# A change to a kernel

A Trainium2 kernel in raw Bass. Each change is traced through the code before it is run; then its result is given, and at the end why.

## The inputs

The reference program's inputs, by name, type and shape:

~~~text
x: float32 [8, 256, 256]
ctx_1024: float32 [8, 77, 256]
L0_xattn_Wq: float32 [256, 256]
L0_xattn_Wk: float32 [256, 256]
L0_xattn_Wv: float32 [256, 256]
L0_xattn_gate: float32 [1, 16, 1, 1]
L0_xattn_ln_g: float32 [256]
L0_xattn_ln_b: float32 [256]
L0_xattn_Wp: float32 [256, 256]
L0_xattn_bp: float32 [256]
L0_ffn_ln1_weight: float32 [256]
L0_ffn_ln1_bias: float32 [256]
L0_ffn_ln2_weight: float32 [256]
L0_ffn_ln2_bias: float32 [256]
L0_ffn_qkv_weight: float32 [384, 256]
L0_ffn_proj_weight: float32 [256, 256]
L0_ffn_router_weight: float32 [16, 256]
L0_ffn_moe_w1: float32 [16, 512, 256]
L0_ffn_moe_w2: float32 [16, 256, 512]
~~~

## The kernel

This version passes the check below. Parts that the changes do not touch are left out, as marked.

~~~python
from contextlib import ExitStack
import numpy as np
import concourse.bass as bass
import concourse.mybir as mybir
F32 = mybir.dt.float32
F16 = mybir.dt.float16
BF16 = mybir.dt.bfloat16
U32 = mybir.dt.uint32
ALU = mybir.AluOpType
ACT = mybir.ActivationFunctionType
AX = mybir.AxisListType
P = 128
B, N, DIM = 8, 256, 256
HALVES = N // P
CTX = 77
H, HD = 16, 16
KV_H = 4
REP = H // KV_H
# ... lines 19 to 21 left out
NT = B * N // P
E, TOP, FFN = 16, 2, 512
CAP = -(-B * N * TOP * 5 // (E * 4))
TRASH = E * CAP
EPS = 1e-5
SCALE = HD ** -0.5
QKV = (H + 2 * KV_H) * HD
PAIRS = H // 2
GROUP = 8
PARTS = 4
STACK = PARTS * HD
ROWS = STACK + 2
VW = HD + 1
# ... lines 35 to 41 left out
def wait(eng, semaphore, value):
    if not isinstance(value, int) or value > 0:
        eng.wait_ge(semaphore, value)
def hold(eng, held, semaphore, value):
    eng.wait_ge(semaphore, value)
    eng.sem_inc(held, 1)
class Own:
    def __init__(self, eng, semaphore, base):
        self.eng, self.semaphore, self.base, self.n = eng, semaphore, base, 0
    def step(self, instruction):
        instruction.then_inc(self.semaphore, 1)
        self.n += 1
    def settle(self):
        self.eng.wait_ge(self.semaphore, self.base + self.n)
def heads(ap):
    return ap.rearrange("p (h d) -> p h d", d=HD)
def cross_attention(nc, sb, sem, s):
    ps = s.ps
    xn = sb("xn", [P, HALVES, DIM])
# ... lines 61 to 63 left out
    qs = [sb(f"qs{i}", [ROWS, H, N], F16) for i in range(2)]
    ks = [sb(f"ks{i}", [ROWS, H, KEYS], F16) for i in range(2)]
    vh = [sb(f"vh{i}", [P, 3, H, VW], F16) for i in range(2)]
    vl = [sb(f"vl{i}", [P, 3, H, VW], F16) for i in range(2)]
    v0f = sb("v0f", [CTX, DIM])
    tv0 = [sb(f"tv0{i}", [P, DIM]) for i in range(2)]
    nmx = sb("nmx", [P, HALVES, H], F16)
# ... lines 71 to 74 left out
    rs = sb("rs", [P, HALVES, H])
    o32 = sb("o32", [P, HALVES, DIM])
    ob = sb("ob", [P, HALVES, DIM], BF16)
    z = sb("z", [P, HALVES, DIM])
# ... lines 79 to 101 left out
    with nc.Block() as block:
        @block.sync
        def _(sp):
            s.stacks = list(zip(qs, ks))
            s.load_constants(sp)
            def stack(dst, src, g, rows):
                for r in rows:
                    sp.dma_start(dst[r * HD:(r + 1) * HD, g * GROUP:(g + 1) * GROUP, :],
                                 src[:, g, :]).then_inc(stacked, 16)
# ... lines 111 to 144 left out
        def _(pool):
# ... lines 146 to 159 left out
            def add_bias(b):
                pool.wait_ge(xn_done, b + 1)
                for t in range(HALVES):
                    i = pool.tensor_tensor(s.x1[:, HALVES * b + t, :], s.x1[:, HALVES * b + t, :],
                                           s.bp_sb[:], ALU.add)
                i.then_inc(bias_added, 1)
            def hi(b, p):
# ... lines 167 to 170 left out
                pool.tensor_scalar(ph[p % 2][:, 0:2, :], pf[p % 2][:, 0:2, :], 1.0, 0.0, ALU.mult,
                                   ALU.add).then_inc(p_hi, 1)
                hold(pool, held_pool, exped, 3 * t + 3)
                pool.tensor_scalar(ph[p % 2][0:CTX_SOFT, 2, :], pf[p % 2][0:CTX_SOFT, 2, :], 1.0, 0.0,
                                   ALU.mult, ALU.add).then_inc(p_hi, 1)
                pool.wait_ge(p_hi, 2 * t + 2)
                pool.tensor_tensor(pl[p % 2][0:CTX_SOFT, 2, :], pf[p % 2][0:CTX_SOFT, 2, :],
                                   ph[p % 2][0:CTX_SOFT, 2, :], ALU.subtract).then_inc(ctx_lo, 1)
# ... lines 179 to 199 left out
        def _(pe):
            def transposes(src, bank):
                for f in range(2):
                    for t in range(HALVES):
                        i = pe.transpose(ps[:, bank, f * N + t * P:f * N + (t + 1) * P],
                                         src[:, t, f * P:(f + 1) * P], s.id32[:])
# ... lines 206 to 229 left out
            def project_v(a, c):
# ... lines 231 to 234 left out
                for n in range(2):
                    for f in range(2):
                        i = pe.matmul(ps[:, 7, n * DIM:(n + 1) * DIM], xct[:, f, n * P:(n + 1) * P],
                                      s.wv_sb[:, f, :], start=f == 0, stop=f == 1)
                i.then_inc(v_ps, 1)
            def project_ctx_v(a):
                pe.wait_ge(v_lo, 2 * a + 1)
                for f in range(2):
                    i = pe.matmul(ps[0:CTX, 7, 0:DIM], xct[:, f, N:KEYS], s.wv_sb[:, f, :],
                                  start=f == 0, stop=f == 1)
                i.then_inc(v_ps, 1)
            def spread_v0(a):
                pe.wait_ge(v0_done, a + 1)
                pe.wait_ge(v_lo, 2 * a + 2)
                pe.matmul(ps[:, 7, 0:DIM], s.ctx0_sb[:], v0f[:], start=True, stop=True).then_inc(v0_ps, 1)
# ... lines 250 to 288 left out
            def values(b, par, p, e):
# ... lines 290 to 296 left out
                for q in range(HALVES):
                    n = 0
                    for left, right in ((ph, vh), (ph, vl), (pl, vh)):
                        for c in range(3):
                            k = P if c < 2 else CTX_SOFT
                            slab, at = (e, c * N) if c < 2 else (2, e * N)
                            i = pe.matmul(ps[:, 5 + q, h * VW:(h + 1) * VW],
                                          left[p % 2][0:k, slab, at + q * P:at + (q + 1) * P],
                                          right[par][0:k, c, h, :], start=n == 0, stop=n == 8)
# ... lines 306 to 315 left out
            def project_out(c):
                pe.wait_ge(zt_done, 2 * c + 2)
                for t in range(HALVES):
                    for f in range(2):
                        i = pe.matmul(ps[:, 7, t * DIM:(t + 1) * DIM], zt[:, f, t * P:(t + 1) * P],
# ... lines 321 to 336 left out
            def iteration(b, a, c, par):
                odd = 1 - par
                for p in range(PAIRS):
# ... lines 340 to 347 left out
                    def value(e):
                        if p == 0 and c is not None:
                            values(c, odd, PAIRS - 1, e)
                        elif p > 0 and b is not None:
                            values(b, par, p - 1, e)
# ... lines 353 to 406 left out
        def _(act):
            def copy(dst, src):
                return act.activation(dst, src, ACT.Copy)
# ... lines 410 to 420 left out
            def split_v(a, par):
                act.wait_ge(v_ps, 2 * a + 1)
                copy(vh[par][:, 0:2, :, 0:HD],
                     ps[:, 7, :].rearrange("p (c h d) -> p c h d", c=2, h=H)).then_inc(v_hi, 1)
            def split_ctx_v(a, par):
                act.wait_ge(v_ps, 2 * a + 2)
                copy(v0f[:], ps[0:CTX, 7, 0:DIM]).then_inc(v0_done, 1)
                copy(vh[par][0:CTX, 2, :, 0:HD], heads(ps[0:CTX, 7, 0:DIM])).then_inc(v_hi, 1)
# ... lines 429 to 432 left out
            def exponentials(b, p):
                t = PAIRS * b + p
                if not (isinstance(b, int) and t < 2):
                    act.wait_ge(p_lo, t - 1)
                    act.wait_ge(ctx_lo, t - 1)
                for e in range(2):
                    act.wait_ge(scores, 3 * t + e + 1)
                    act.activation(pf[p % 2][:, e, :], ps[:, e, :], ACT.Exp, scale=SCALE).then_inc(exped, 1)
                act.wait_ge(scores, 3 * t + 3)
                act.activation(pf[p % 2][0:CTX_SOFT, 2, :], ps[0:CTX_SOFT, 2, :], ACT.Exp,
                               scale=SCALE).then_inc(exped, 1)
            def affine(dst, gain, bias, done):
                for f in range(2):
                    act.activation(dst[:, f, :], ps[:, 7, f * N:(f + 1) * N], ACT.Identity,
                                   bias=bias[:, f:f + 1], scale=gain[:, f:f + 1]).then_inc(done, 1)
# ... lines 448 to 458 left out
            def store_qkv(c, t):
                act.wait_ge(qkv_ps, 2 * c + t + 1)
                copy(s.qkv[:, HALVES * c + t, :], ps[:, 7, 0:QKV]).then_inc(qkv_done, 1)
            def iteration(b, a, c, par):
                odd = 1 - par
                for p in range(PAIRS):
# ... lines 465 to 473 left out
                    if b is not None:
                        exponentials(b, p)
# ... lines 476 to 494 left out
            copy(s.id16[:], s.id32[:]).then_inc(s.id16_done, 1)
# ... lines 496 to 505 left out
        def _(dve):
            C_STEPS = 15
            def moments(own, src, bn, mv, ve, ready):
                for t in range(HALVES):
                    own.step(dve.bn_stats(bn[:, t, :], src(t)))
                hold(dve, held_dve, own.semaphore, own.base + own.n)
                for t in range(HALVES):
                    own.step(dve.bn_aggr(mv[:, t, :], bn[:, t, :]))
                own.settle()
                dve.tensor_scalar(ve[:], mv[:, :, 1], EPS, None, ALU.add).then_inc(ready, 1)
            def center(dst, src, mv, rstd):
                for t in range(HALVES):
                    i = dve.tensor_scalar(dst(t), src(t), mv[:, t, 0:1], rstd[:, t:t + 1], ALU.subtract,
                                          ALU.mult)
# ... lines 520 to 524 left out
            def norm_x(own, first, last):
                for t in range(first, last):
                    own.step(dve.bn_stats(bn_a[:, t, :], s.x1[:, t, :]))
                own.settle()
                for t in range(first, last):
                    own.step(dve.bn_aggr(mv_a[:, t, :], bn_a[:, t, :]))
                own.settle()
                dve.tensor_scalar(ve_a[:, first:last], mv_a[:, first:last, 1], EPS, None,
                                  ALU.add).then_inc(var_a, 1)
            def center_x(a):
                for t in range(HALVES):
                    n = HALVES * a + t
                    i = dve.tensor_scalar(xn[:, t, :], s.x1[:, n, :], mv_a[:, n, 0:1], rstd_a[:, n, :],
                                          ALU.subtract, ALU.mult)
                i.then_inc(xn_done, 1)
            def split_q(a):
                dve.wait_ge(q_hi, a + 1)
                dve.tensor_tensor(ql[:], ps[:, 7, :].rearrange("p (g n) -> p g n", g=2), qh[:],
                                  ALU.subtract).then_inc(q_lo, 1)
            def split_k(a, g):
                dve.wait_ge(k_hi, 2 * a + g + 1)
                dve.tensor_tensor(kl[:, g, :], ps[:, 7, 0:KEYS], kh[:, g, :],
                                  ALU.subtract).then_inc(k_lo, 1)
            def split_v(a, par):
                dve.wait_ge(v_hi, 2 * a + 1)
                dve.tensor_tensor(vl[par][:, 0:2, :, 0:HD],
                                  ps[:, 7, :].rearrange("p (c h d) -> p c h d", c=2, h=H),
                                  vh[par][:, 0:2, :, 0:HD], ALU.subtract).then_inc(v_lo, 1)
            def split_ctx_v(a, par):
                dve.wait_ge(v_hi, 2 * a + 2)
                dve.tensor_tensor(vl[par][0:CTX, 2, :, 0:HD], heads(ps[0:CTX, 7, 0:DIM]),
                                  vh[par][0:CTX, 2, :, 0:HD], ALU.subtract).then_inc(v_lo, 1)
            def gate_v0(a, par):
                dve.wait_ge(v0_ps, a + 1)
                dve.tensor_tensor(heads(tv0[par][:]), heads(ps[:, 7, 0:DIM]),
                                  s.tgate[:].unsqueeze(2).to_broadcast([P, H, HD]),
                                  ALU.mult).then_inc(tv0_done, 1)
            def max_unit(a, u):
                p, t = u // HALVES, u % HALVES
                dve.wait_ge(max_ps, UNITS * a + u + 1)
                dve.tensor_reduce(nmx[:, t, 2 * p:2 * p + 2], ps[:, 3:5, 0:SOFT], AX.X, ALU.max,
                                  negate=True).then_inc(max_done, 1)
            def lo(b, p):
                t = PAIRS * b + p
                dve.wait_ge(p_hi, 2 * t + 1)
                dve.tensor_tensor(pl[p % 2][:, 0:2, :], pf[p % 2][:, 0:2, :], ph[p % 2][:, 0:2, :],
                                  ALU.subtract).then_inc(p_lo, 1)
            def attended(own, c, par):
                dve.wait_ge(pv, PAIRS * c + PAIRS)
                out = ps[:, 5:7, 0:H * VW].rearrange("p q (h w) -> p q h w", w=VW)
                own.step(dve.reciprocal(rs[:], out[:, :, :, HD]))
                own.settle()
                for t in range(HALVES):
                    i = dve.tensor_tensor(heads(o32[:, t, :]), out[:, t, :, 0:HD],
                                          rs[:, t, :].unsqueeze(2).to_broadcast([P, H, HD]), ALU.mult)
                i.then_inc(pv_read, 1)
                dve.wait_ge(pv_read, c + 1)
                own.step(dve.tensor_tensor(ob[:], o32[:], tv0[par][:].unsqueeze(1).to_broadcast(
                    [P, HALVES, DIM]), ALU.add))
# ... lines 584 to 588 left out
            def residual(own, c):
                dve.wait_ge(wp_ps, c + 1)
                dve.wait_ge(bias_added, c + 1)
                for t in range(HALVES):
                    i = dve.tensor_tensor(s.x1[:, HALVES * c + t, :], ps[:, 7, t * DIM:(t + 1) * DIM],
                                          s.x1[:, HALVES * c + t, :], ALU.add)
                i.then_inc(wp_read, 1)
                hold(dve, held_dve, wp_read, c + 1)
                moments(own, rows(s.x1, c), bn_c, mv_c, ve_c, var_c)
            def second_norm(own, c):
                dve.wait_ge(rstd_c_done, 3 * c + 2)
                own.step(center(rows(s.hid, c), rows(s.x1, c), mv_c, rstd_c))
                hold(dve, held_dve, own_c, own.base + own.n)
                moments(own, rows(s.hid, c), bn_c, mv_c, ve_c, var_c)
            def center_second(c):
                dve.wait_ge(rstd_c_done, 3 * c + 3)
                center(part(z), rows(s.hid, c), mv_c, rstd_c).then_inc(y_done, 1)
# ... lines 606 to 650 left out
                        if p == 5:
                            center_second(c)
                    unit()
                    assert not units
                if own is not None:
                    assert own.n == C_STEPS, own.n
            own = Own(dve, own_a, 0)
            dve.wait_ge(s.x_in[0], 16)
            norm_x(own, 0, HALVES)
            dve.wait_ge(s.x_in[1], 16)
            norm_x(own, HALVES, NT)
            dve.wait_ge(rstd_a_done, 1)
            iteration(None, 0, None, 1)
            dve.wait_ge(rstd_a_done, 2)
            iteration(0, 1, None, 0)
            with dve.Fori(0, (B - 2) // 2) as i:
                for odd in (0, 1):
                    n = 2 * i + 1 + odd
                    iteration(n, n + 1, n - 1, 1 - odd)
            iteration(B - 1, None, B - 2, 1)
# ... lines 671 to 714 stand in the diff
            for half in range(HALVES):
# ... lines 716 to 837 stand in the diff
                    for f in range(2):
# ... lines 839 to 856 stand in the diff
    probs = sb("probs", [P, NT, E])
    best = sb("best", [P, NT, 8])
    which = sb("which", [P, NT, 8], U32)
    whichf = sb("whichf", [P, NT, TOP])
    hot = [sb(f"hot{k}", [P, NT, E]) for k in range(TOP)]
    both = sb("both", [P, NT, E])
    earlier = sb("earlier", [P, NT, E])
    place = sb("place", [P, NT, E])
    tmp = [sb(f"tmp_e{k}", [P, NT, E]) for k in range(2)]
    at, base, keep, row = ([sb(f"{n}{k}", [P, NT]) for k in range(TOP)] for n in ("at", "base", "keep", "row"))
    shifted, exp_done, both_done, counted = sem("shifted_e"), sem("exp_done_e"), sem("both_done"), sem("counted")
    own_e = sem("own_e")
    def over_experts(ap):
        return ap[:].unsqueeze(2).to_broadcast([P, NT, E])
    def over_tiles(ap):
        return ap[:].unsqueeze(1).to_broadcast([P, NT, E])
    with nc.Block() as block:
        @block.scalar
        def _(act):
            act.wait_ge(shifted, 1)
            act.activation(probs[:], probs[:], ACT.Exp).then_inc(exp_done, 1)
        @block.tensor
        def _(pe):
            pe.wait_ge(both_done, 1)
            pe.matmul(ps[:, 5, 0:NT * E], s.before_sb[:, 0, :], both[:].rearrange("p t e -> p (t e)"),
                      start=True, stop=True).then_inc(counted, 1)
            pe.matmul(ps[:, 6, 0:NT * E], s.before_sb[:, 1, :], both[:].rearrange("p t e -> p (t e)"),
                      start=True, stop=True).then_inc(counted, 1)
        @block.vector
        def _(dve):
            own = Own(dve, own_e, 0)
            def do(*instructions):
                for i in instructions:
                    own.step(i)
                own.settle()
            def tiles(bank):
                return ps[:, bank, 0:NT * E].rearrange("p (t e) -> p t e", e=E)
            do(dve.tensor_reduce(mx[:], tiles(4), AX.X, ALU.max))
            dve.tensor_tensor(probs[:], tiles(4), over_experts(mx), ALU.subtract).then_inc(shifted, 1)
            dve.wait_ge(exp_done, 1)
            do(dve.tensor_reduce(tot[:], probs[:], AX.X, ALU.add))
            do(dve.reciprocal(inv[:], tot[:]))
            do(dve.tensor_tensor(probs[:], probs[:], over_experts(inv), ALU.mult))
            do(*(dve.max(best[:, t, :], probs[:, t, :]) for t in range(NT)))
            do(*(dve.max_index(which[:, t, :], best[:, t, :], probs[:, t, :]) for t in range(NT)))
            do(dve.tensor_copy(whichf[:], which[:, :, 0:TOP]))
            do(*(dve.tensor_tensor(hot[k][:], over_tiles(s.experts_sb), over_experts(whichf[:, :, k]),
                                   ALU.is_equal) for k in range(TOP)))
            dve.tensor_tensor(both[:], hot[0][:], hot[1][:], ALU.add).then_inc(both_done, 1)
            do(dve.memset(earlier[:, 0, :], 0.0))
            dve.wait_ge(counted, 2)
            for t in range(1, NT):
                do(dve.tensor_tensor(earlier[:, t, :], tiles(6)[:, t - 1, :], earlier[:, t - 1, :], ALU.add))
            do(dve.tensor_tensor(place[:], tiles(5), earlier[:], ALU.add))
            for k in range(TOP):
                do(dve.tensor_tensor(tmp[0][:], hot[k][:], place[:], ALU.mult),
                   dve.tensor_tensor(tmp[1][:], hot[k][:], over_tiles(s.base_sb), ALU.mult))
                do(dve.tensor_reduce(at[k][:], tmp[0][:], AX.X, ALU.add),
                   dve.tensor_reduce(base[k][:], tmp[1][:], AX.X, ALU.add))
                do(dve.tensor_scalar(keep[k][:], at[k][:], float(CAP), None, ALU.is_lt))
                do(dve.tensor_tensor(s.gates[k][:], best[:, :, k], keep[k][:], ALU.mult),
                   dve.tensor_tensor(row[k][:], base[k][:], at[k][:], ALU.add),
                   dve.tensor_scalar(at[k][:], at[k][:], float(CAP - 1), None, ALU.min))
                do(dve.tensor_tensor(row[k][:], row[k][:], s.trash_sb[:, k, :], ALU.subtract),
                   dve.tensor_tensor(at[k][:], at[k][:], base[k][:], ALU.add))
                do(dve.tensor_tensor(row[k][:], row[k][:], keep[k][:], ALU.mult),
                   dve.tensor_copy(s.read_rows[k][:], at[k][:]))
                do(dve.tensor_tensor(row[k][:], row[k][:], s.trash_sb[:, k, :], ALU.add))
                do(dve.tensor_copy(s.write_rows[k][:], row[k][:]))
def run_experts(nc, sb, sem, s):
    ps = s.ps
    w1r = [sb(f"w1r{i}", [P, 2, FFN]) for i in range(2)]
    w2r = [sb(f"w2r{i}", [P, FFN // P, DIM]) for i in range(2)]
    xr = [sb(f"xr{i}", [P, len(EXPERT_TILES), DIM]) for i in range(2)]
# ... lines 931 to 937 stand in the diff
    weights_in = [sem("weights_in0"), sem("weights_in1")]
    rows_in = [sem("rows_in0"), sem("rows_in1")]
    y_out = [sem("y_out0"), sem("y_out1")]
# ... lines 941 to 947 stand in the diff
    with nc.Block() as block:
        @block.sync
        def _(sp):
            def load_weights(e, par):
                sp.dma_start(w1r[par][:], s.w1[e].rearrange("(f p) n -> p f n", p=P)).then_inc(weights_in[par], 16)
                sp.dma_start(w2r[par][:], s.w2[e].rearrange("(f p) n -> p f n", p=P)).then_inc(weights_in[par], 16)
            def load_rows(e, par):
                full = s.slots_dram[0:E * CAP].rearrange("(e r) d -> e r d", e=E)[e]
                sp.dma_start(xr[par][:, 0:LAST, :], full[0:FULL].rearrange("(t p) d -> p t d", p=P)).then_inc(rows_in[par], 16)
                sp.dma_start(xr[par][0:CAP - FULL, LAST, :], full[FULL:CAP]).then_inc(rows_in[par], 16)
            def store(e, par):
                sp.wait_ge(y_done, LAST * e + e + LAST + 1)
                full = s.ffn_dram.rearrange("(e r) d -> e r d", e=E)[e]
                sp.dma_start(full[0:FULL].rearrange("(t p) d -> p t d", p=P), y[par][:, 0:LAST, :]).then_inc(y_out[par], 16)
                sp.dma_start(full[FULL:CAP], y[par][0:CAP - FULL, LAST, :]).then_inc(y_out[par], 16)
            for n in range(2):
                load_weights(n, n)
            sp.wait_ge(scattered, 16 * TOP * NT)
            sp.wait_ge(zeroed, 16 * s.N_ZERO)
            for n in range(2):
                load_rows(n, n)
            with sp.Fori(0, (E - 2) // 2) as i:
                for par in (0, 1):
                    e = 2 * i + par
                    sp.wait_ge(xt_ps, e + 1)
                    load_rows(e + 2, par)
                    store(e, par)
                    load_weights(e + 2, par)
            for e in (E - 2, E - 1):
                store(e, e % 2)
            for par in (0, 1):
                sp.wait_ge(y_out[par], 32 * E // 2)
            sp.sem_inc(ys_done, 1)
            for t in range(NT):
                sp.wait_ge(weighed, t + 1)
                sp.dma_start(s.out_rows[t], s.x1[:, t, :]).then_inc(out_done, 16)
            sp.wait_ge(out_done, 16 * NT)
        @block.gpsimd
        def _(pool):
            pool.wait_ge(zeroed, 16 * s.N_ZERO)
            for t in range(NT):
                for k in range(TOP):
# ... lines 990 to 1004 stand in the diff
                pe.wait_ge(rows_in[par], 32 * (e // 2 + 1) if isinstance(e, int) else 16 * (e - par) + 32)
                wait(pe, xt_done, 2 * e)
                for f in range(2):
                    for n, (at, m) in enumerate(EXPERT_TILES):
                        i = pe.transpose(ps[:, f, at:at + m], xr[par][0:m, n, f * P:(f + 1) * P],
                                         s.id32[0:m, 0:m])
                i.then_inc(xt_ps, 1)
            def up(e, par):
                pe.wait_ge(weights_in[par], 32 * (e // 2 + 1) if isinstance(e, int) else 16 * (e - par) + 32)
                pe.wait_ge(xt_done, 2 * e + 2)
                for j in range(F):
                    if not (isinstance(e, int) and e == 0 and j < 2):
                        pe.wait_ge(up_done, F * e + j - 1)
                    for f in range(2):
                        i = pe.matmul(ps[:, 2 + j % 2, 0:CAP], w1r[par][:, f, j * P:(j + 1) * P],
                                      xt[par][:, f, :], start=f == 0, stop=f == 1)
                    i.then_inc(up_ps, 1)
            def down(e, par):
                pe.wait_ge(up_done, F * e + F)
                for n, (at, m) in enumerate(EXPERT_TILES):
                    wait(pe, y_done, len(EXPERT_TILES) * (e - 1) + n + 1)
                    for j in range(F):
                        i = pe.matmul(ps[0:m, 4 + n, 0:DIM], act_t[par][:, j, at:at + m], w2r[par][:, j, :],
# ... lines 1028 to 1037 left out
            with pe.Fori(1, E // 2 - 1) as i:
                for par in (0, 1):
                    expert(2 * i + par, par)
            expert(E - 2, 0)
            expert(E - 1, 1, last=True)
        @block.scalar
        def _(act):
# ... lines 1045 to 1049 left out
            with act.Fori(0, E // 2) as i:
# ... lines 1051 to 1053 left out
        def _(dve):
            def copy_xt(e, par):
                dve.wait_ge(xt_ps, e + 1)
                for f in range(2):
                    dve.tensor_copy(xt[par][:, f, :], ps[:, f, 0:CAP]).then_inc(xt_done, 1)
            def copy_y(e, par):
                wait(dve, y_out[par], 32 * (e // 2) if isinstance(e, int) else 16 * (e - par))
                for n, (at, m) in enumerate(EXPERT_TILES):
                    dve.wait_ge(down_ps, len(EXPERT_TILES) * e + n + 1)
                    dve.tensor_copy(y[par][0:m, n, :], ps[0:m, 4 + n, 0:DIM]).then_inc(y_done, 1)
            def expert(e, par, last=False):
                if not last:
                    copy_xt(e + 1, 1 - par)
                copy_y(e, par)
            copy_xt(0, 0)
            expert(0, 0)
            expert(1, 1)
            with dve.Fori(1, E // 2 - 1) as i:
                for par in (0, 1):
                    expert(2 * i + par, par)
# ... lines 1074 to 1085 stand in the diff
                   trash_rows, stack_rows, out):
    with ExitStack() as whole:
        s = Shared()
        def allocator(stack):
            def sb(name, shape, dt=F32):
                return stack.enter_context(nc.sbuf_tensor(name, shape, dt))
            return sb
        def sem(name):
            return whole.enter_context(nc.semaphore(name))
        sb = allocator(whole)
        s.ps = whole.enter_context(nc.psum_tensor("ps", [P, 8, 512], F32))
        s.slots_dram = nc.dram_tensor("expert_slots", (TRASH + TOP * NT * P, DIM), F32).ap()
        s.ffn_dram = nc.dram_tensor("expert_results", (E * CAP, DIM), F32).ap()
        s.w1, s.w2 = w1, w2
        s.out_rows = out.rearrange("b (h p) d -> (b h) p d", p=P)
        s.x1 = sb("x1", [P, NT, DIM])
        s.hid = sb("hid", [P, NT, DIM])
        s.id32 = sb("id32", [P, P])
        s.minus_half = sb("minus_half", [P, NT])
        s.wproj_sb = sb("wproj_sb", [P, 2, DIM])
        s.wr_sb = sb("wr_sb", [P, 2, E])
        s.w2n_sb, s.b2n_sb = sb("w2n_sb", [P, DIM]), sb("b2n_sb", [P, DIM])
        s.before_sb = sb("before_sb", [P, 2, P])
        s.experts_sb, s.base_sb = sb("experts_sb", [P, E]), sb("base_sb", [P, E])
        s.trash_sb = sb("trash_sb", [P, TOP, NT])
        s.gates = [sb(f"gates{k}", [P, NT]) for k in range(TOP)]
        s.read_rows = [sb(f"read_rows{k}", [P, NT], U32) for k in range(TOP)]
        s.write_rows = [sb(f"write_rows{k}", [P, NT], U32) for k in range(TOP)]
# ... lines 1114 to 1118 left out
        s.qkv = sb("qkv", [P, NT, QKV])
        with ExitStack() as first:
            sb = allocator(first)
            s.zeros = sb("zeros", [P, 4 * DIM])
            s.id16 = sb("id16", [P, P], F16)
            s.wq_sb, s.wk_sb, s.wv_sb, s.wp_sb = (
                sb(n, [P, 2, DIM]) for n in ("wq_sb", "wk_sb", "wv_sb", "wp_sb"))
            s.wqkv_sb = sb("wqkv_sb", [P, 2, QKV])
            s.g_sb, s.b_sb, s.g1_sb, s.b1_sb = (sb(n, [P, 2]) for n in ("g_sb", "b_sb", "g1_sb", "b1_sb"))
            s.bp_sb = sb("bp_sb", [P, DIM])
            s.gate_sb, s.tgate = sb("gate_sb", [P, H]), sb("tgate", [P, H])
            s.ctx0_sb = sb("ctx0_sb", [CTX, P])
            s.ctx_sb = sb("ctx_sb", [P, B, 2, CTX])
            first_ones = [(s.id32, ident), (s.wq_sb, wq), (s.ctx_sb, ctx_t)]
# ... lines 1133 to 1136 left out
            late = [(s.wproj_sb, wproj), (s.wr_sb, wrouter), (s.w2n_sb, ln2_w.partition_broadcast(P)),
                    (s.b2n_sb, ln2_b.partition_broadcast(P)), (s.before_sb, before),
# ... lines 1139 to 1143 left out
            s.N_ZERO = E * CAP // (4 * P)
            def load_constants(sp):
                sp.dma_start(s.x1[:, 0:2, :], x_tiles[:, 0:2, :]).then_inc(s.x_in[0], 16)
                for dst, src in first_ones:
                    sp.dma_start(dst[:], src).then_inc(s.first_in, 16)
                sp.dma_start(s.x1[:, 2:NT, :], x_tiles[:, 2:NT, :]).then_inc(s.x_in[1], 16)
                for dst, src in early:
                    sp.dma_start(dst[:], src).then_inc(s.const_in, 16)
# ... lines 1152 to 1154 left out
                for dst, src in late:
                    sp.dma_start(dst[:], src).then_inc(s.late_in, 16)
            def clear_slots(sp):
                view = s.slots_dram[0:E * CAP].rearrange("(n p r) d -> n p (r d)", p=P, r=4)
# ... lines 1159 to 1164 left out
        s.ln2 = whole.enter_context(nc.sbuf_tensor("ln2", [P, NT, DIM], F32))
# ... lines 1166 to 1174 left out
def kernel(**inputs):
# ... lines 1176 to 1180 left out
    def by_head_dim(w):
        return w.reshape(DIM, 2, GROUP, HD).transpose(0, 1, 3, 2).reshape(DIM, DIM)
# ... lines 1183 to 1187 left out
    before = np.stack([np.triu(np.ones((P, P), np.float32), 1), np.ones((P, P), np.float32)], axis=1)
    trash = (TRASH + np.arange(TOP * NT * P, dtype=np.float32).reshape(TOP, NT, P)).transpose(2, 0, 1)
    arrays = {
# ... lines 1191 to 1195 left out
        "gate": a["L0_xattn_gate"].reshape(H),
# ... lines 1197 to 1212 left out
        "experts": np.arange(E, dtype=np.float32),
        "expert_base": np.arange(E, dtype=np.float32) * CAP,
        "trash_rows": trash,
        "stack_rows": np.repeat(np.array([0, 1, 1], np.float16), H * KEYS).reshape(3, H, KEYS),
# ... lines 1217 to 1219 left out
    for name in _INS:
        array = np.ascontiguousarray(arrays[name])
        feeds[f"in_{name}"] = array
        args.append(nc.dram_tensor(f"in_{name}", array.shape, mybir.dt.from_np(array.dtype),
                                   kind="ExternalInput").ap())
    args.append(nc.dram_tensor("out", (B, N, DIM), F32, kind="ExternalOutput").ap())
# ... lines 1226 to 1228 left out
~~~

## The check

Each version is built for the chip and then run in the instruction-level simulator with its race detector on. The run must end, and the outputs must be finite and agree with the reference within bounds. A version can fail by a data race, a semaphore race, a deadlock, NaN or inf, wrong values, a read of memory that it has not written, or a refusal by the build. The simulator fills memory that was never written with NaN and refuses most reads of bytes that still belong to an earlier tile.

## Change 1, to the kernel above

~~~diff
--- before.py
+++ after.py
@@ -671,44 +671,47 @@
             iteration(None, None, B - 1, 0)
 def second_attention(nc, sb, sem, s):
     ps = s.ps
-    prod = [sb(f"prod{i}", [P, B, DIM]) for i in range(2)]
+    RING = 4
+    prod = [sb(f"prod{i}", [P, B, DIM]) for i in range(RING)]
     sc = [sb(f"sc{i}", [P, B, B, H]) for i in range(HALVES)]
     red = [sb(f"red{i}", [P, B, H]) for i in range(HALVES)]
     inv = [sb(f"inv{i}", [P, B, H]) for i in range(HALVES)]
     ao = [sb(f"ao{i}", [P, B, DIM]) for i in range(HALVES)]
     aot = [sb(f"aot{i}", [P, 2, P]) for i in range(2)]
-    bn = sb("bn_d", [P, B, 6])
+    ln2t = [sb(f"ln2t{i}", [P, 2, P]) for i in range(2)]
+    bn = [sb(f"bn_d{i}", [P, B, 6]) for i in range(HALVES)]
     mv = [sb(f"mv_d{i}", [P, B, 2]) for i in range(HALVES)]
     ve = [sb(f"ve_d{i}", [P, B]) for i in range(HALVES)]
     rstd = [sb(f"rstd_d{i}", [P, B]) for i in range(HALVES)]
-    centered = [sb(f"centered{i}", [P, DIM]) for i in range(2)]
+    scaled = [sb(f"scaled{i}", [P, DIM]) for i in range(2)]
     masked = sem("masked")
     prod_pool, prod_dve, prod_read = sem("prod_pool"), sem("prod_dve"), sem("prod_read")
     shifted, exp_done, weighted = sem("shifted"), sem("exp_done"), sem("weighted")
-    ao_done, ao_ps, aot_done, proj_ps, hid_done = sem("ao_done"), sem("ao_ps"), sem("aot_done"), sem("proj_ps"), sem("hid_done")
-    var_d, rstd_done, centered_done, ln2_done = sem("var_d"), sem("rstd_d_done"), sem("centered_done"), sem("ln2_done")
+    ao_ps, aot_done, proj_ps, hid_done = sem("ao_ps"), sem("aot_done"), sem("proj_ps"), sem("hid_done")
+    var_d, rstd_done, ln2_done = sem("var_d"), sem("rstd_d_done"), sem("ln2_done")
     ln2_ps, ln2t_done, logits_ps = sem("ln2_ps"), sem("ln2t_done"), sem("logits_ps")
-    own_d = sem("own_d")
-    own_pool = sem("own_pool_d")
-    ROUNDS = 2 * B
+    own_d, scaled_done = sem("own_d"), sem("scaled_done")
+    ROUNDS = 2 * HALVES * B
     POOL_KV = 3
-    def score_product(eng, half, k, g, dst):
-        n = B - k
-        q = s.qkv[:, half::HALVES, g * REP * HD:(g + 1) * REP * HD][:, k:B, :]
-        key = s.qkv[:, HALVES * k + half, H * HD + g * HD:H * HD + (g + 1) * HD]
-        return eng.tensor_tensor(
-            dst[:, 0:n, g * REP * HD:(g + 1) * REP * HD].rearrange("p q (r d) -> p q r d", d=HD),
-            q.rearrange("p q (r d) -> p q r d", d=HD),
-            key.unsqueeze(1).unsqueeze(1).to_broadcast([P, n, REP, HD]), ALU.mult)
-    def value_product(eng, half, q, g, dst):
-        n = q + 1
-        at = (H + KV_H) * HD + g * HD
-        v = s.qkv[:, half::HALVES, at:at + HD][:, 0:n, :]
-        w = sc[half][:, q, 0:n, g * REP:(g + 1) * REP]
-        return eng.tensor_tensor(
-            dst[:, 0:n, g * REP * HD:(g + 1) * REP * HD].rearrange("p k (r d) -> p k r d", d=HD),
-            w.unsqueeze(3).to_broadcast([P, n, REP, HD]),
-            v.unsqueeze(2).to_broadcast([P, n, REP, HD]), ALU.mult)
+    def product(eng, n, g):
+        values, half, r = n // (HALVES * B), n // B % HALVES, n % B
+        dst = prod[n % RING]
+        over = slice(g * REP * HD, (g + 1) * REP * HD)
+        if values:
+            at = (H + KV_H) * HD + g * HD
+            left = sc[half][:, r, 0:r + 1, g * REP:(g + 1) * REP].unsqueeze(3).to_broadcast([P, r + 1, REP, HD])
+            right = s.qkv[:, half::HALVES, at:at + HD][:, 0:r + 1, :].unsqueeze(2).to_broadcast([P, r + 1, REP, HD])
+            m = r + 1
+        else:
+            m = B - r
+            key = s.qkv[:, HALVES * r + half, H * HD + g * HD:H * HD + (g + 1) * HD]
+            left = s.qkv[:, half::HALVES, over][:, r:B, :].rearrange("p q (r d) -> p q r d", d=HD)
+            right = key.unsqueeze(1).unsqueeze(1).to_broadcast([P, m, REP, HD])
+        return eng.tensor_tensor(dst[:, 0:m, over].rearrange("p q (r d) -> p q r d", d=HD), left, right, ALU.mult)
+    TILES = [("project", n) for n in range(B)]
+    for k in range(B):
+        TILES += [("logits", k), ("project", B + k)]
+    TILES += [("logits", B + k) for k in range(B)]
     with nc.Block() as block:
         @block.gpsimd
         def _(pool):
@@ -716,122 +719,148 @@
                 for q in range(B - 1):
                     i = pool.memset(sc[half][:, q, q + 1:B, :], MASKED)
                 i.then_inc(masked, 1)
-            for half in range(HALVES):
-                for r in range(ROUNDS):
-                    n = ROUNDS * half + r
-                    if n >= 2:
-                        pool.wait_ge(prod_read, n - 1)
-                    if r == B:
-                        pool.wait_ge(weighted, half + 1)
-                    for g in range(KV_H - POOL_KV, KV_H):
-                        i = (score_product if r < B else value_product)(pool, half, r % B, g, prod[n % 2])
-                    i.then_inc(prod_pool, 1)
+            for n in range(ROUNDS):
+                if n >= RING:
+                    pool.wait_ge(prod_read, n - RING + 1)
+                if n >= HALVES * B and n % B == 0:
+                    pool.wait_ge(weighted, n // B - 1)
+                for g in range(KV_H - POOL_KV, KV_H):
+                    i = product(pool, n, g)
+                i.then_inc(prod_pool, 1)
             for half in range(HALVES):
                 pool.wait_ge(var_d, half + 1)
                 pool.tensor_tensor(rstd[half][:], ve[half][:], s.minus_half[:, 0:B],
                                    ALU.pow).then_inc(rstd_done, 1)
-                for k in range(B):
-                    t, n = HALVES * k + half, B * half + k
-                    pool.tensor_tensor(s.x1[:, t, :], s.x1[:, t, :], s.hid[:, t, :], ALU.add)
-                    pool.wait_ge(centered_done, n + 1)
-                    pool.tensor_tensor(centered[n % 2][:], centered[n % 2][:], s.w2n_sb[:],
-                                       ALU.mult).then_inc(own_pool, 1)
-                    pool.wait_ge(own_pool, n + 1)
-                    pool.tensor_tensor(s.ln2[:, t, :], centered[n % 2][:], s.b2n_sb[:],
-                                       ALU.add).then_inc(ln2_done, 1)
         @block.vector
         def _(dve):
             own = Own(dve, own_d, 0)
-            def round_(half, r):
-                n = ROUNDS * half + r
+            def products(n):
+                if n >= HALVES * B and n % B == 0:
+                    dve.wait_ge(weighted, n // B - 1)
                 for g in range(KV_H - POOL_KV):
-                    i = (score_product if r < B else value_product)(dve, half, r % B, g, prod[n % 2])
+                    i = product(dve, n, g)
                 i.then_inc(prod_dve, 1)
+            def reduce(n):
+                values, half, r = n // (HALVES * B), n // B % HALVES, n % B
                 dve.wait_ge(prod_dve, n + 1)
                 dve.wait_ge(prod_pool, n + 1)
-                if r < B:
-                    q = B - r
-                    dve.tensor_reduce(sc[half][:, r:B, r, :],
-                                      prod[n % 2][:, 0:q, :].rearrange("p q (h d) -> p q h d", d=HD),
+                if values:
+                    dve.tensor_reduce(ao[half][:, r, :], prod[n % RING][:, 0:r + 1, :].rearrange("p k x -> p x k"),
                                       AX.X, ALU.add).then_inc(prod_read, 1)
                 else:
-                    q = r - B
-                    dve.tensor_reduce(ao[half][:, q, :],
-                                      prod[n % 2][:, 0:q + 1, :].rearrange("p k x -> p x k"),
+                    dve.tensor_reduce(sc[half][:, r:B, r, :],
+                                      prod[n % RING][:, 0:B - r, :].rearrange("p q (h d) -> p q h d", d=HD),
                                       AX.X, ALU.add).then_inc(prod_read, 1)
-            def softmax(half):
-                by_key = sc[half][:].rearrange("p q k h -> p q h k")
-                dve.wait_ge(prod_read, ROUNDS * half + B)
-                own.step(dve.tensor_reduce(red[half][:], by_key, AX.X, ALU.max))
+            def by_key(half):
+                return sc[half][:].rearrange("p q k h -> p q h k")
+            def shift(half):
+                dve.wait_ge(masked, half + 1)
+                dve.wait_ge(prod_read, B * half + B)
+                own.step(dve.tensor_reduce(red[half][:], by_key(half), AX.X, ALU.max))
                 own.settle()
                 dve.tensor_tensor(sc[half][:], sc[half][:], red[half][:].unsqueeze(2).to_broadcast(
                     [P, B, B, H]), ALU.subtract).then_inc(shifted, 1)
+            def weigh(half):
                 dve.wait_ge(exp_done, half + 1)
-                own.step(dve.tensor_reduce(red[half][:], by_key, AX.X, ALU.add))
+                own.step(dve.tensor_reduce(red[half][:], by_key(half), AX.X, ALU.add))
                 own.settle()
                 own.step(dve.reciprocal(inv[half][:], red[half][:]))
                 own.settle()
                 dve.tensor_tensor(sc[half][:], sc[half][:], inv[half][:].unsqueeze(2).to_broadcast(
                     [P, B, B, H]), ALU.mult).then_inc(weighted, 1)
-                dve.wait_ge(weighted, half + 1)
-            def hidden(half):
-                for k in range(B):
-                    t, n = HALVES * k + half, B * half + k
-                    dve.wait_ge(proj_ps, n + 1)
-                    dve.tensor_tensor(s.hid[:, t, :], ps[:, 2 + n % 2, 0:DIM], s.hid[:, t, :],
-                                      ALU.add).then_inc(hid_done, 1)
-                    dve.wait_ge(hid_done, n + 1)
-                    own.step(dve.bn_stats(bn[:, k, :], s.hid[:, t, :]))
+            def hidden(n):
+                half, k = n // B, n % B
+                t = HALVES * k + half
+                dve.wait_ge(proj_ps, n + 1)
+                dve.tensor_tensor(s.hid[:, t, :], ps[:, 2 + n % 2, 0:DIM], s.hid[:, t, :],
+                                  ALU.add).then_inc(hid_done, 1)
+            def stats(n):
+                half, k = n // B, n % B
+                dve.wait_ge(hid_done, n + 1)
+                own.step(dve.bn_stats(bn[half][:, k, :], s.hid[:, HALVES * k + half, :]))
+            def variance(half):
                 own.settle()
                 for k in range(B):
-                    own.step(dve.bn_aggr(mv[half][:, k, :], bn[:, k, :]))
+                    own.step(dve.bn_aggr(mv[half][:, k, :], bn[half][:, k, :]))
                 own.settle()
                 dve.tensor_scalar(ve[half][:], mv[half][:, :, 1], EPS, None, ALU.add).then_inc(var_d, 1)
-                dve.wait_ge(rstd_done, half + 1)
-                for k in range(B):
-                    t, n = HALVES * k + half, B * half + k
-                    if n >= 2:
-                        dve.wait_ge(ln2_done, n - 1)
-                    dve.tensor_scalar(centered[n % 2][:], s.hid[:, t, :], mv[half][:, k, 0:1],
-                                      rstd[half][:, k:k + 1], ALU.subtract,
-                                      ALU.mult).then_inc(centered_done, 1)
-            for half in range(HALVES):
-                dve.wait_ge(masked, half + 1)
-                for r in range(B):
-                    round_(half, r)
-                softmax(half)
-                for r in range(B, ROUNDS):
-                    round_(half, r)
-            for half in range(HALVES):
-                hidden(half)
+            def scale(n):
+                half, k = n // B, n % B
+                dve.scalar_tensor_tensor(scaled[n % 2][:], s.hid[:, HALVES * k + half, :], mv[half][:, k, 0:1],
+                                         s.w2n_sb[:], ALU.subtract, ALU.mult).then_inc(scaled_done, 1)
+            def norm(n):
+                half, k = n // B, n % B
+                if k == 0:
+                    dve.wait_ge(rstd_done, half + 1)
+                dve.wait_ge(scaled_done, n + 1)
+                dve.scalar_tensor_tensor(s.ln2[:, HALVES * k + half, :], scaled[n % 2][:],
+                                         rstd[half][:, k:k + 1], s.b2n_sb[:], ALU.mult,
+                                         ALU.add).then_inc(ln2_done, 1)
+            products(0)
+            for n in range(ROUNDS):
+                if n + 1 < ROUNDS:
+                    products(n + 1)
+                reduce(n)
+                if n in (B - 1, 2 * B - 1):
+                    shift(n // B)
+                if n in (B + 1, 2 * B + 1):
+                    weigh(n // B - 1)
+                if n >= 3 * B:
+                    hidden(n - 3 * B)
+                    if n > 3 * B:
+                        stats(n - 3 * B - 1)
+            stats(B - 1)
+            variance(0)
+            scale(0)
+            for k in range(B):
+                if k + 1 < B:
+                    scale(k + 1)
+                norm(k)
+                hidden(B + k)
+                if k >= 1:
+                    stats(B + k - 1)
+            stats(2 * B - 1)
+            variance(1)
+            scale(B)
+            for k in range(B):
+                if k + 1 < B:
+                    scale(B + k + 1)
+                norm(B + k)
         @block.scalar
         def _(act):
-            for half in range(HALVES):
+            def exponentials(half):
                 act.wait_ge(shifted, half + 1)
                 act.activation(sc[half][:], sc[half][:], ACT.Exp, scale=SCALE).then_inc(exp_done, 1)
-            for half in range(HALVES):
-                for k in range(B):
-                    n = B * half + k
-                    act.wait_ge(ao_ps, n + 1)
-                    act.activation(aot[n % 2][:], ps[:, n % 2, 0:2 * P].rearrange("p (f t) -> p f t", f=2),
-                                   ACT.Copy).then_inc(aot_done, 1)
-            for n in range(NT):
-                act.wait_ge(ln2_ps, n + 1)
-                act.activation(aot[n % 2][:], ps[:, n % 2, 0:2 * P].rearrange("p (f t) -> p f t", f=2),
-                               ACT.Copy).then_inc(ln2t_done, 1)
+            def evacuate(what, n):
+                src, dst, ready, done = {"project": (0, aot, ao_ps, aot_done),
+                                         "logits": (6, ln2t, ln2_ps, ln2t_done)}[what]
+                act.wait_ge(ready, n + 1)
+                act.activation(dst[n % 2][:], ps[:, src + n % 2, 0:2 * P].rearrange("p (f t) -> p f t", f=2),
+                               ACT.Copy).then_inc(done, 1)
+            exponentials(0)
+            exponentials(1)
+            for what, n in TILES:
+                evacuate(what, n)
         @block.tensor
         def _(pe):
-            def transpose_tile(src, n):
+            def transpose_tile(src, bank):
                 for f in range(2):
-                    i = pe.transpose(ps[:, n % 2, f * P:(f + 1) * P], src[:, f * P:(f + 1) * P], s.id32[:])
+                    i = pe.transpose(ps[:, bank, f * P:(f + 1) * P], src[:, f * P:(f + 1) * P], s.id32[:])
                 return i
-            for half in range(HALVES):
-                for k in range(B):
-                    n = B * half + k
-                    pe.wait_ge(prod_read, ROUNDS * half + B + k + 1)
+            def transposed(what, n):
+                half, k = n // B, n % B
+                if what == "project":
+                    pe.wait_ge(prod_read, (HALVES + half) * B + k + 1)
                     if n >= 2:
                         pe.wait_ge(aot_done, n - 1)
-                    transpose_tile(ao[half][:, k, :], n).then_inc(ao_ps, 1)
+                    transpose_tile(ao[half][:, k, :], n % 2).then_inc(ao_ps, 1)
+                else:
+                    pe.wait_ge(ln2_done, n + 1)
+                    if n >= 2:
+                        pe.wait_ge(ln2t_done, n - 1)
+                    transpose_tile(s.ln2[:, HALVES * k + half, :], 6 + n % 2).then_inc(ln2_ps, 1)
+            def multiplied(what, n):
+                if what == "project":
                     pe.wait_ge(aot_done, n + 1)
                     if n >= 2:
                         pe.wait_ge(hid_done, n - 1)
@@ -839,18 +868,18 @@
                         i = pe.matmul(ps[:, 2 + n % 2, 0:DIM], aot[n % 2][:, f, :], s.wproj_sb[:, f, :],
                                       start=f == 0, stop=f == 1)
                     i.then_inc(proj_ps, 1)
-            for half in range(HALVES):
-                for k in range(B):
-                    t, n = HALVES * k + half, B * half + k
-                    pe.wait_ge(ln2_done, n + 1)
-                    if n >= 2:
-                        pe.wait_ge(ln2t_done, n - 1)
-                    transpose_tile(s.ln2[:, t, :], n).then_inc(ln2_ps, 1)
+                else:
+                    t = HALVES * (n % B) + n // B
                     pe.wait_ge(ln2t_done, n + 1)
                     for f in range(2):
-                        i = pe.matmul(ps[:, 4, t * E:(t + 1) * E], aot[n % 2][:, f, :], s.wr_sb[:, f, :],
+                        i = pe.matmul(ps[:, 4, t * E:(t + 1) * E], ln2t[n % 2][:, f, :], s.wr_sb[:, f, :],
                                       start=f == 0, stop=f == 1)
                     i.then_inc(logits_ps, 1)
+            for i, tile in enumerate(TILES):
+                transposed(*tile)
+                if i > 0:
+                    multiplied(*TILES[i - 1])
+            multiplied(*TILES[-1])
 def route(nc, sb, sem, s):
     ps = s.ps
     mx, tot, inv = (sb(n, [P, NT]) for n in ("mx_e", "tot_e", "inv_e"))
@@ -931,7 +960,8 @@
     xt = [sb(f"xt{i}", [P, 2, CAP]) for i in range(2)]
     act_t = [sb(f"act_t{i}", [P, FFN // P, CAP]) for i in range(2)]
     y = [sb(f"y{i}", [P, len(EXPERT_TILES), DIM]) for i in range(2)]
-    got = [[sb(f"got{k}{i}", [P, DIM]) for i in range(2)] for k in range(TOP)]
+    GOT = 6
+    got = [[sb(f"got{k}{i}", [P, DIM]) for i in range(GOT)] for k in range(TOP)]
     F = FFN // P
     FULL = CAP // P * P
     LAST = len(EXPERT_TILES) - 1
@@ -941,7 +971,8 @@
     zeroed, scattered = s.zeroed, sem("scattered")
     xt_ps, xt_done, up_ps, up_done, down_ps, y_done = (
         sem("xt_ps_f"), sem("xt_done_f"), sem("up_ps"), sem("up_done"), sem("down_ps"), sem("y_done_f"))
-    gathered = [sem("gathered0"), sem("gathered1")]
+    gathered = [sem(f"gathered{i}") for i in range(GOT)]
+    summed = sem("summed")
     weighed, out_done = sem("weighed"), sem("out_done")
     own_f = sem("own_f")
     ys_done = sem("ys_done")
@@ -990,15 +1021,17 @@
                     pool.indirect_dma_start(
                         s.slots_dram, bass.IndirectOffsetOnAxis(ap=s.write_rows[k][:, t:t + 1], axis=0),
                         s.ln2[:, t, :], None).then_inc(scattered, 16)
+            for t in range(NT):
+                pool.tensor_tensor(s.x1[:, t, :], s.x1[:, t, :], s.hid[:, t, :], ALU.add).then_inc(summed, 1)
             pool.wait_ge(ys_done, 1)
             for t in range(NT):
-                if t >= 2:
-                    pool.wait_ge(weighed, t - 1)
+                if t >= GOT:
+                    pool.wait_ge(weighed, t - GOT + 1)
                 for k in range(TOP):
                     pool.indirect_dma_start(
-                        got[k][t % 2][:], None, s.ffn_dram,
+                        got[k][t % GOT][:], None, s.ffn_dram,
                         bass.IndirectOffsetOnAxis(ap=s.read_rows[k][:, t:t + 1], axis=0)
-                    ).then_inc(gathered[t % 2], 16)
+                    ).then_inc(gathered[t % GOT], 16)
         @block.tensor
         def _(pe):
             def transposes(e, par):
@@ -1074,12 +1107,13 @@
             expert(E - 2, 0)
             expert(E - 1, 1, last=True)
             own = Own(dve, own_f, 0)
+            dve.wait_ge(summed, NT)
             for t in range(NT):
-                dve.wait_ge(gathered[t % 2], 16 * TOP * (t // 2 + 1))
-                own.step(dve.scalar_tensor_tensor(s.x1[:, t, :], got[0][t % 2][:], s.gates[0][:, t:t + 1],
+                dve.wait_ge(gathered[t % GOT], 16 * TOP * (t // GOT + 1))
+                own.step(dve.scalar_tensor_tensor(s.x1[:, t, :], got[0][t % GOT][:], s.gates[0][:, t:t + 1],
                                                   s.x1[:, t, :], ALU.mult, ALU.add))
                 own.settle()
-                dve.scalar_tensor_tensor(s.x1[:, t, :], got[1][t % 2][:], s.gates[1][:, t:t + 1],
+                dve.scalar_tensor_tensor(s.x1[:, t, :], got[1][t % GOT][:], s.gates[1][:, t:t + 1],
                                          s.x1[:, t, :], ALU.mult, ALU.add).then_inc(weighed, 1)
 def bass_xattn_moe(nc, x, ctx_t, wq, wk, wv, gate, ln_g, ln_b, wp, bp, ln1_w, ln1_b, ln2_w, ln2_b,
                    wqkv, wproj, wrouter, w1, w2, ident, before, ctx0_row, experts, expert_base,
~~~

### Trace

1. Hunks in order.
 - Setup of `second_attention`: `prod` goes from 2 to `RING = 4` slots. `ln2t`, a per-half `bn`, `scaled`, `scaled_done` and one `product(eng, n, g)` are new; `centered` and `own_pool` go. `ROUNDS = 2 * HALVES * B` and a `TILES` list is added.
 - Pool: one loop over 32 rounds, and the layer norm arithmetic after `rstd` is gone.
 - Vector: `products`, `reduce`, `shift`, `weigh`, `hidden`, `stats`, `variance`, `scale`, `norm` are interleaved.
 - Scalar: both exponentials, then evacuations in `TILES` order, from banks 0/1 into `aot` and 6/7 into `ln2t`.
 - Tensor: `transposed(TILES[i])` followed by `multiplied(TILES[i-1])`. Banks 0/1, 2/3, 6/7 and 4.
 - `run_experts`: `GOT = 6` slots, six `gathered` semaphores, and `summed` for the x1 + hid sum on Pool.

2. Round numbering. n = 0..7 are scores of half 0, 8..15 scores of half 1, 16..23 values of half 0, 24..31 values of half 1. Pool at n = 4 waits `prod_read >= 1`, which is `reduce(0)`, the reader of slot 0. At n = 17 it waits for 14, which is `reduce(13)` in slot 1. At n = 31 it waits for 28, `reduce(27)`, slot 3. Vector's `products(n + 1)` follows `reduce(n - 3)` on its own strict FIFO queue. Vector writes columns 0..63 and Pool writes 64..255, so the two writers do not overlap. `reduce(n)` waits for `prod_dve` and `prod_pool` at n + 1. The ring is sound.

3. Does the moved `masked` wait leave a hole? Memsets write `sc[half][:, q, q+1:B, :]` (key above query); reduces write `sc[half][:, r:B, r, :]` (query at or above key). These are disjoint bytes. `reduce(0)` also waits for `prod_pool >= 1`, and that increment stands behind the memsets on Pool. `shift` waits `masked` before reading the whole tensor, which closes the question.

4. Softmax order on Vector. n = 7: `products(8)`, `reduce(7)`, `shift(0)`, with `prod_read` at 8. n = 8 and 9 write `sc[1]` only, while ScalarE exponentiates `sc[0]`. n = 9 ends with `weigh(0)`. `products(16)` is called in trip 15 and waits `weighted >= 1`, already issued. `shift(1)` stands in trip 15 and `weigh(1)` in trip 17; between them Vector reads only `sc[0]` of the two `sc` tensors, and `ao[0]` is written. `products(24)`, in trip 23, waits `weighted >= 2`, issued in trip 17. No cycle appears here. Pool waits for the same counts at n = 16 and 24.

5. TensorE's first trips. `TILES[0..7]` = project 0..7; `TILES[8]` = `("logits", 0)`; `TILES[9]` = project 8; `TILES[10]` = logits 1. With i = 0, `transposed(project 0)` waits `prod_read >= 17`, met by `reduce(16)`. With i = 1, `transposed(project 1)` waits for 18, then `multiplied(project 0)` waits `aot_done >= 1`. ScalarE has supplied that after `ao_ps >= 1`. For `aot`, ScalarE's evacuation n waits `ao_ps >= n + 1`; TensorE reaches that transpose only after `multiplied(n - 2)`, the last reader of the slot. Bank n % 2 is guarded by `aot_done >= n - 1`. Banks 2/3 are guarded by `hid_done >= n - 1`.

6. The middle trips with `hidden`. In Vector's trip 24, `hidden(0)` waits `proj_ps >= 1`. `multiplied(project 0)` stands behind only `transposed(project 1)`, whose `prod_read >= 18` was met in trip 17. In trip 30, `hidden(6)` waits `proj_ps >= 7`. That is `multiplied(project 6)` at i = 7, behind `transposed(project 7)` with `prod_read >= 24`, met in trip 23. `multiplied(6)` waits `hid_done >= 5`, met by `hidden(4)`. This proceeds.

7. Does the same skew hold across the change of tile kind at i = 8? TensorE runs `transposed("logits", 0)` first, whose opening line is `pe.wait_ge(ln2_done, n + 1)`, so `ln2_done >= 1`. Only afterwards does it reach `multiplied(*TILES[i - 1])` = `multiplied("project", 7)`, the eighth increment of `proj_ps`.
 Vector in trip 31 calls `hidden(7)`: `dve.wait_ge(proj_ps, n + 1)` with n = 7, so 8.
 The only increment of `ln2_done` is in `norm`. `norm(0)` stands after the loop, behind `stats(B - 1)`, `variance(0)`, `scale(0)` and `scale(1)`. All are on Vector's queue behind `hidden(7)`.

8. Can anything else supply either count? `proj_ps` rises only in `multiplied("project", n)`; project 8 is multiplied at i = 10, later on TensorE. `ln2_done` no longer rises on Pool, because that block was removed. The wait is an engine stream wait ahead of the matmuls. The Trainium skill's "TensorE: Matmul & The Clock Gate" allows only weight loads to be pulled ahead, and matmuls stay in program order. So `proj_ps` stays at 7 and `ln2_done` at 0: TensorE waits for Vector and Vector waits for TensorE, on every schedule.

9. Is anything met earlier? Space per partition in this stage: x1, hid and ln2 take 48 KiB, qkv 24, `prod` 32, `sc` 8, `ao` 16, others roughly 15. That is near 143 KiB, far below about 208. `scalar_tensor_tensor` takes SBUF tensors and a `[P, 1]` scalar, and all start at partition 0. The `hidden` add has one PSUM input, as permitted. `stats(n)` waits `hid_done >= n + 1`. TensorE writes banks 0 to 3 before the stall, ScalarE reads 0/1 behind `ao_ps`, and Vector reads 2/3 behind `proj_ps`. No unordered pair was found in the part that runs.

10. The remaining places, briefly. `scale` and `norm` use two slots with `scaled_done`. `norm` follows `rstd_done`, while `scale` needs only `mv`, which is settled inside `variance`. In `run_experts`, t = 6 waits `weighed >= 1` before slot 0 is refilled, and Vector waits 32 * (t // 6 + 1) on that slot's semaphore. `summed >= 16` precedes the x1 use. Nothing faulty shows, and the run does not arrive there.

11. Weighing. The certain fault is the cycle at i = 8: `transposed("logits", 0)` waits for `norm(0)`, `norm(0)` sits behind `hidden(7)`, and `hidden(7)` waits for `multiplied("project", 7)` behind that transpose. No race or build refusal was found ahead of it. The forecast is a deadlock in the second attention block.

Verdict before the run: it deadlocks (chance of passing: 3 in 100).

### Result

The version deadlocked.

~~~text
DeadlockException: Deadlock detected!
simulate(): machine quiescent with 35 timeline(s) still parked — deadlock:
  core 0 I-4668: parked on SemWait { wait: SyncWait { sync_type: semaphore, id: 168, ant_name: Some("var_d"), wait_mode: sem_ge_imm, wait_value: Some(1), wait_reg: None }, receive_overhead_ns: 35 }
  core 0 I-4852: parked on SemWait { wait: SyncWait { sync_type: semaphore, id: 166, ant_name: Some("proj_ps"), wait_mode: sem_ge_imm, wait_value: Some(8), wait_reg: None }, receive_overhead_ns: 7 }
  core 0 I-4984: parked on SemWait { wait: SyncWait { sync_type: semaphore, id: 171, ant_name: Some("ln2_ps"), wait_mode: sem_ge_imm, wait_value: Some(1), wait_reg: None }, receive_overhead_ns: 8 }
[cut]
~~~

## Trying a fix

Step 7 found it: Vector parks on `proj_ps` 8, Pool on `var_d` 1, ScalarE on `ln2_ps` 1; TensorE's line is cut. `TILES` sets it off, and every later `("project", B + k)` repeats it behind logits k + 1. Projects must run one tile further ahead.

~~~diff
--- before.py
+++ after.py
@@ -709,8 +709,8 @@
             right = key.unsqueeze(1).unsqueeze(1).to_broadcast([P, m, REP, HD])
         return eng.tensor_tensor(dst[:, 0:m, over].rearrange("p q (r d) -> p q r d", d=HD), left, right, ALU.mult)
-    TILES = [("project", n) for n in range(B)]
-    for k in range(B):
-        TILES += [("logits", k), ("project", B + k)]
-    TILES += [("logits", B + k) for k in range(B)]
+    TILES = [("project", n) for n in range(B + 1)]
+    for k in range(B - 1):
+        TILES += [("logits", k), ("project", B + 1 + k)]
+    TILES += [("logits", k) for k in range(B - 1, 2 * B)]
     with nc.Block() as block:
         @block.gpsimd
~~~

Project 7 is now multiplied behind transpose 8, which needs only `prod_read` 25. Project 8 + k is multiplied behind logits k, whose `norm(k)` precedes `hidden(8 + k)`. ScalarE follows the same list; 16 tiles of each kind remain, and the slot guards still point backwards. No memory or semaphore is added. The risk is a race or wrong value in the unreached norm, routing or gather code, where reading found none. Chance of passing: 90 in 100.

The patched version failed with a data race.

~~~text
RaceCondition: Single-core race (core 0)
WRITE(scaled0) without proper synchronization with prior op READ(scaled0) which is DVE instruction #649, but this WRITE is only synchronized with DVE instructions through #647.
Prior Instruction I-4940 : DVE TensorScalarPtr wait:S[scaled_done]>=9 out=[dt.float32@ln2_set+256:[[4096, 128], [1, 256]]] in=[dt.float32@scaled0_set:[[256, 128], [1, 256]], dt.float32@rstd_d1_set:[[8, 128], [1, 1]], dt.float32@b2n_sb_set:[[256, 128], [1, 256]]] op0=AluOpType.mult reverse0=False op1=AluOpType.add reverse1=False apply_transpose=False is_tensor_scalar_addr=False is_scalar_tensor_tensor=True is_tensor_tensor_scan=False negate_second_output=False  update:S[ln2_done]++1
[cut]
~~~

### A second try, on top of the first

The first fault is gone: the run gets past the old cycle, and a race that it hid shows. The message is cut after the prior instruction, `norm(8)`: it waits `scaled_done` 9 and reads `scaled0` as #649. The write is `scale(10)`, next on Vector. `norm(8)` waited only for `scale(8)`, #647; #648 is `scale(9)`. So no wait covers the read before `scaled[0]` is rewritten; queue order alone is not enough. The two-slot `scale`/`norm` pair of the change set it off. All later `scale` calls of the last loop repeat it; in the first loop the `proj_ps` wait of `hidden` stands between and covers the read. `scale(n)` has to wait for `norm(n - 2)`, whose count is `ln2_done` n - 1. One wait inside `scale` covers every call.

~~~diff
--- before.py
+++ after.py
@@ -787,4 +787,6 @@
             def scale(n):
                 half, k = n // B, n % B
+                if n >= 2:
+                    dve.wait_ge(ln2_done, n - 1)
                 dve.scalar_tensor_tensor(scaled[n % 2][:], s.hid[:, HALVES * k + half, :], mv[half][:, k, 0:1],
                                          s.w2n_sb[:], ALU.subtract, ALU.mult).then_inc(scaled_done, 1)
~~~

`scale(10)` now waits for `ln2_done` 9, which `norm(8)` supplies. In both loops `norm(n - 2)` stands ahead of `scale(n)` on Vector, so the wait cannot close a cycle; `scale(8)` needs 7 and eight are issued. Only `norm` raises the count. Vector's `prod` reuse is covered by the `prod_dve` waits, Pool's by its `prod_read` wait, and the gather slots by `own.settle` and `weighed`. The remaining risk is another unordered reuse in the routing or expert blocks. Chance of passing: 88 in 100.

The patched version passed the check.

The run confirms both patches together; it was not made on a chip. The new `TILES` order and the `ln2_done` wait cure both faults and keep the interleaving, giving up any overlap of `scale(n)` with the end of `norm(n - 2)`. "needs only `prod_read` 25" omits `aot_done` 7; "waited only for `scale(8)`" omits `rstd_done` 2; "reading found none" missed the reuse of `scaled`. No further place shows.

## Why change 1 failed

The rule for the deadlock comes from the code: one engine's stream waits in order, and a skew of one tile puts the next tile's wait ahead of the previous tile's matmul. Before the change, TensorE multiplied each tile before it transposed the next, and issued all projections before any logits tile.

The race has its own rule, which the second run shows: the race detector asks that Vector's rewrite of a slot stand behind a wait or an explicit drain that covers the last reader of the slot, directly or through other waits, also when that reader is on Vector itself. A wait for the producer's count covers the write, not the read that follows it. Before the change, Vector waited `ln2_done >= n - 1` before it refilled a `centered` slot; the change dropped that wait when the reader moved from Pool to Vector, where the producer already stood.

A chip would hang on the first fault too: the Trainium skill's "Debugging Trainium Hangs" lists unsatisfiable semaphore waits as a cause. Neither fault was run there, and whether the race would give a wrong value on a chip is not shown.

The trace in hindsight. The forecast was right. Step 7 decided it, and step 8 excluded other suppliers of `proj_ps` and `ln2_done`; both hold. Step 10 left one check undone: `scale(10)` directly follows `norm(8)` and rewrites the same slot of `scaled`, with no wait between them. The first run stopped before `scale(0)`; once the order of tiles was mended, the next run reported exactly this race, so "Nothing faulty shows" was too generous. Step 2 is right that the ring is sound, but for Vector's own rewrite it gives only queue order as the reason, which the second run shows is not enough. What covers `reduce(n - 3)` before `products(n + 1)` is the `prod_dve >= n` wait in `reduce(n - 1)`: it counts `products(n - 1)`, which follows that read on Vector. The absence of a race ahead of the stall, claimed in step 9, agrees with the reported first failure. No deciding step rested on left-out lines.

To carry over. When a software skew puts the next tile's wait ahead of the previous tile's matmul, check each change of tile kind in the issue list: the next wait must not depend on a result that needs the matmul still held back. When a producer and its reader come to stand on one engine, keep the wait that guards the reuse of their slot.
